# A change to a kernel

A Trainium2 kernel in Tile for eight cores. Each change is traced through the code before it is run; then its result is given, and at the end why.

## The inputs

From the reference program:

~~~python
kernel_name = 'mk_decoder_postln_d1_seqx_r4_0fdf3f'
~~~

The reference program's inputs, by name, type and shape, before any split over the cores:

~~~text
x: bfloat16 [8, 512, 256]
ctx_512: bfloat16 [8, 1024, 128]
L0_attn_W_qkv: bfloat16 [256, 3072]
L0_attn_RF: bfloat16 [16, 64, 64]
L0_attn_W_out: bfloat16 [1024, 256]
L0_attn_b_out: bfloat16 [256]
L0_xattn_Wk: bfloat16 [256, 256]
L0_xattn_bk: bfloat16 [256]
L0_xattn_Wq: bfloat16 [256, 256]
L0_xattn_bq: bfloat16 [256]
L0_xattn_Wv: bfloat16 [256, 256]
L0_xattn_bv: bfloat16 [256]
L0_xattn_Wck: bfloat16 [128, 256]
L0_xattn_bck: bfloat16 [256]
L0_xattn_Wcq: bfloat16 [256, 256]
L0_xattn_bcq: bfloat16 [256]
L0_xattn_Wcv: bfloat16 [128, 256]
L0_xattn_bcv: bfloat16 [256]
L0_xattn_Wp: bfloat16 [256, 256]
L0_xattn_bp: bfloat16 [256]
L0_ffn_gate_w: bfloat16 [8, 256]
L0_ffn_gate_b: bfloat16 [8]
L0_ffn_w1: bfloat16 [8, 1024, 256]
L0_ffn_b1: bfloat16 [8, 1024]
L0_ffn_w2: bfloat16 [8, 256, 1024]
L0_ffn_b2: bfloat16 [8, 256]
~~~

## The kernel

This version passes the check below. Parts that the changes do not touch are left out, as marked.

~~~python
from concourse import mybir
import concourse.bass as bass
from concourse.masks import make_identity
BF = mybir.dt.bfloat16
F32 = mybir.dt.float32
U32 = mybir.dt.uint32
I32 = mybir.dt.int32
ET = mybir.EngineType
AF = mybir.ActivationFunctionType
OP = mybir.AluOpType
AX = mybir.AxisListType
PSUM = bass.MemoryType.PSUM
def input_shard_spec():
    C = ("core_a", "core_b", "hbm")
    return {"x": (C, None, None), "ctx_512": (C, None, None)}
def kernel(tc, ins, outs):
    nc = tc.nc
# ... lines 18 to 23 stand in the diff
        tc.tile_pool(name="pp", bufs=8) as ppool,
        tc.tile_pool(name="sh", bufs=1) as shp,
        tc.tile_pool(name="psA", bufs=2, space=PSUM) as psA,
        tc.tile_pool(name="psF", bufs=2, space=PSUM) as psF,
        tc.tile_pool(name="psP", bufs=1, space=PSUM) as psP,
        tc.tile_pool(name="psB", bufs=1, space=PSUM) as psB,
    ):
        def ct(shape, dt=BF, name=None):
            return cp.tile(shape, dt, name=name)
        def big():
            return psA.tile([128, 1024], F32, name="big")
        def ff():
            return psF.tile([128, 512], F32, name="ff")
        def ffb():
            return psF.tile([128, 1024], BF, name="ffb", tag="ff")
        def sm():
            return psB.tile([128, 512], F32, name="sm")
        def smb():
            return psB.tile([128, 1024], BF, name="smb", tag="sm")
        warm = cp.tile([128, 512], BF, name="warm")
        V.memset(warm[:], 0.0)
        rfbd = cp.tile([128, 8, 128], BF, name="rfbd", tag="rf")
        V.memset(rfbd[:], 0.0)
        W = I["attn_W_qkv"]
        wkT = shp.tile([128, 8, 256], BF, name="wkT", tag="s0")
        wqT = shp.tile([128, 8, 256], BF, name="wqT", tag="s1")
        SY.dma_start_transpose(out=wkT[:], in_=W[:, 1024:2048])
        rf = I["attn_RF"].rearrange("(j t) d r -> t d j r", t=2)
        SY.dma_start(out=rfbd[0:64, :, 0:64], in_=rf[0])
        SY.dma_start(out=rfbd[64:128, :, 64:128], in_=rf[1])
        xT = ct([128, 2, 512], name="xT")
        SY.dma_start_transpose(out=xT[:], in_=I["x"][0])
        xtok = ct([128, 4, 256], name="xtok")
        SY.dma_start(out=xtok[:], in_=I["x"][0].rearrange("(t p) d -> p t d", p=128))
        SY.dma_start_transpose(out=wqT[:], in_=W[:, 0:1024])
        wva = shp.tile([128, 2, 1024], BF, name="wva", tag="s2")
        SY.dma_start(out=wva[:], in_=W.rearrange("(k p) n -> p k n", p=128)[:, :, 2048:3072])
        wout = shp.tile([128, 8, 256], BF, name="wout", tag="s3")
        SY.dma_start(out=wout[:], in_=I["attn_W_out"].rearrange("(j p) n -> p j n", p=128))
        ctxT = ct([128, 1024], name="ctxT")
        SY.dma_start_transpose(out=ctxT[:].rearrange("p (o n) -> p o n", o=1), in_=I["ctx_512"][0])
        def bcast_row(name, n=256):
            t = ct([128, n], name="bc_" + name)
            G.dma_start(out=t[:], in_=I[name][None, :].to_broadcast([128, n]))
            return t
        def wload(name, kk):
            t = ct([128, kk, 256], name="w_" + name)
            SY.dma_start(out=t[:], in_=I[name].rearrange("(k p) n -> p k n", p=128))
            return t
        wck_, wcv_ = wload("xattn_Wck", 1), wload("xattn_Wcv", 1)
        wq_, wcq_, wk_, wv_ = wload("xattn_Wq", 2), wload("xattn_Wcq", 2), wload("xattn_Wk", 2), wload("xattn_Wv", 2)
        wp_ = wload("xattn_Wp", 2)
        bout = bcast_row("attn_b_out")
        brow = cp.tile([1, 3, 16, 32], BF, name="brow", tag="brw")
        V.memset(brow[:], 0.0)
        for (nm, si, o) in (("bck", 2, 16), ("bq", 0, 0), ("bcq", 0, 16), ("bk", 1, 0)):
            G.dma_start(out=brow[0:1, si, :, o:o + 16], in_=I["xattn_" + nm].rearrange("(o h d) -> o h d", o=1, d=16))
        bcvB, bvB, bpB = bcast_row("xattn_bcv"), bcast_row("xattn_bv"), bcast_row("xattn_bp")
        hsel = ct([16, 8, 128], name="hsel")
        G.memset(hsel[:], 1.0)
        G.affine_select(out=hsel[:], in_=hsel[:], compare_op=OP.is_ge, fill=0.0, base=0,
                        pattern=[[128, 8], [1, 128]], channel_multiplier=-64)
        G.affine_select(out=hsel[:], in_=hsel[:], compare_op=OP.is_ge, fill=0.0, base=63,
                        pattern=[[-128, 8], [-1, 128]], channel_multiplier=64)
        ident = ct([128, 128], name="ident")
        make_identity(nc, ident[:])
        causal = ct([128, 2, 128], name="causal")
        V.memset(causal[:], 1.0)
        G.affine_select(out=causal[:], in_=causal[:], compare_op=OP.is_ge, fill=0.0, base=0,
                        pattern=[[0, 2], [1, 128]], channel_multiplier=-1)
        ones = ct([128, 16], name="ones")
        V.memset(ones[:], 1.0)
        cst = ct([128, 4], F32, name="cst")
        V.memset(cst[:, 0:1], -0.5)
        ltri = ct([128, 128], name="ltri")
        V.memset(ltri[:], 1.0)
        G.affine_select(out=ltri[:], in_=ltri[:], compare_op=OP.is_gt, fill=0.0, base=0,
                        pattern=[[1, 128]], channel_multiplier=-1)
        allone = ct([128, 128], name="allone")
        V.memset(allone[:], 1.0)
        iotaw = ct([128, 256], name="iotaw")
        G.iota(iotaw[:], pattern=[[1, 256]], base=0, channel_multiplier=0, allow_small_or_imprecise_dtypes=True)
        iota8 = ct([128, 8], F32, name="iota8")
        G.iota(iota8[:], pattern=[[1, 8]], base=0, channel_multiplier=0, allow_small_or_imprecise_dtypes=True)
        gbB = bcast_row("ffn_gate_b", 8)
        gw = ct([8, 256], name="gw")
        G.dma_start(out=gw[:], in_=I["ffn_gate_w"][:, :])
        b1r = cp.tile([8, 1024], BF, name="b1r", tag="brw")
        G.dma_start(out=b1r[:], in_=I["ffn_b1"][:, :])
        b2r = ct([8, 256], name="b2r")
        G.dma_start(out=b2r[:], in_=I["ffn_b2"][:, :])
        w1T, w2T = [None] * 8, [None] * 8
        def expert_loads():
            late = {5: ("s2", "s6"), 6: ("s3", "s4")}
            for e in range(8):
                if e in late:
                    w1T[e] = shp.tile([128, 2, 1024], BF, name="w1T%d" % e, tag=late[e][0])
                    w2T[e] = shp.tile([128, 8, 256], BF, name="w2T%d" % e, tag=late[e][1])
                elif e == 7:
                    wt7 = shp.tile([128, 2, 8, 256], BF, name="wt7", tag="s5")
                    w1T[e] = wt7[:, 0].rearrange("p (k a) b -> p k (a b)", k=2)
                    w2T[e] = wt7[:, 1]
                else:
                    w1T[e] = ct([128, 2, 1024], name="w1T%d" % e)
# ... lines 128 to 150 stand in the diff
                    T.matmul(ps[:, hf * 512:hf * 512 + 512], xT[:, kk, t * 128:t * 128 + 128],
                             wfk[:, kk, hf * 512:hf * 512 + 512], start=kk == 0, stop=kk == 1)
            if t % 2:
# ... lines 154 to 183 stand in the diff
                ps = ff()
                for u in range(m):
                    for kk in range(2):
                        T.matmul(ps[:, u * n:u * n + n], wfq[:, kk, (jj + u) * 128:(jj + u) * 128 + 128],
                                 xT[:, kk, lo:lo + n], start=kk == 0, stop=kk == 1)
                dst = phiq[:, jj:jj + m, lo:lo + n]
                src = ps[:, 0:m * n].rearrange("p (j n) -> p j n", j=m)
                if alt and (jj // m) % 2:
# ... lines 192 to 227 stand in the diff
        V.memset(wkp[:], 0.0)
        V.memset(wckp[:], 0.0)
        def hv(t):
            return t[:].rearrange("p k (h d) -> p (k h) d", d=16)
        G.tensor_copy(wckp[:, :, 16:32], hv(wck_))
# ... lines 233 to 245 stand in the diff
        KT = shp.tile([128, 4, 512], BF, name="KT", tag="s1")
        KCT = shp.tile([128, 4, 1024], BF, name="KCT", tag="kct")
        VC = ct([128, 8, 16, 32], name="VC")
        VA = ct([128, 4, 16, 32], name="VA")
        V.memset(VC[:], 0.0)
        V.memset(VA[:], 0.0)
        V.memset(VC[:, :, :, 16:17], 1.0)
        V.memset(VA[:, :, :, 16:17], 1.0)
        x2 = xb
        acc = xb
        x2h = cp.tile([128, 4, 256], BF, name="x2h", tag="rf")
        hTs = [ct([128, 8, 256], name="hT%d" % i) for i in range(2)]
        for h in hTs:
            G.memset(h[:], 0.0)
        xsT = ct([128, 2, 512], name="xsT")
# ... lines 261 to 291 stand in the diff
            mv = wk.tile([128, 2], F32, name="mv" + sx)
            V.bn_aggr(mv[:], st[:])
            rs = wk.tile([128, 2], F32, name="rs" + sx)
            G.tensor_scalar(rs[:, 0:1], mv[:, 1:2], 1e-5, None, OP.add)
            G.tensor_tensor(rs[:, 1:2], rs[:, 0:1], cst[:, 0:1], OP.pow)
            return mv[:, 0:1], rs[:, 1:2]
        def attn1_chunk(lo, n, alt):
            cyc = [0]
            def al(dt):
                cyc[0] += 1
                sh = [128, 512] if dt == F32 else [128, 1024]
                if alt and cyc[0] % 2:
                    return psA.tile(sh, dt, name="a1", tag="big")
                return psF.tile(sh, dt, name="a1f", tag="ff")
            nt = n // 128
            t0 = lo // 128
            m = 512 // n
            ps = al(F32)
            for t in range(nt):
                for j in range(8):
                    T.matmul(ps[:, t * 16 + 2 * j:t * 16 + 2 * j + 2], phiq[:, j, lo + t * 128:lo + t * 128 + 128], ks[:, j, :],
                             start=True, stop=True)
            w = 16 * nt
            nrm = wk.tile([128, 64], F32, name="nrm")
            V.tensor_scalar(nrm[:, 0:w], ps[:, 0:w], 1e-6, None, OP.add)
# ... lines 317 to 342 stand in the diff
                x1b = wk.tile([128, 256], BF, name="x1b")
                V.tensor_scalar(x1b[:], r[:], mu, rs, OP.subtract, OP.mult)
                x1f = wk.tile([128, 256], F32, name="x1f")
# ... lines 346 to 359 stand in the diff
                    for u in range(m):
                        g = gg + u
                        for kk in range(2):
                            T.matmul(ps[:, u * n:u * n + n], wt[:, kk].rearrange("p h z -> p (h z)")[:, g * 128:g * 128 + 128],
                                     x1T[:, kk, lo:lo + n], start=kk == 0, stop=kk == 1)
                    for u in range(m):
                        g = gg + u
                        if alt and gg % 4:
# ... lines 368 to 382 stand in the diff
                for (kt, q0, w) in items:
                    if tot + w > 512:
                        us.append((cur, tot))
                        cur, tot = [], 0
                    cur.append((kt, q0, w, tot))
                    tot += w
                us.append((cur, tot))
                return us
            cross = [(kt, 0, n) for kt in range(8)]
            self_ = [(kt, 0, n) for kt in range(d0)] + [(d0 + i, i * 128, n - i * 128) for i in range(nt)]
            todo = []
            for g in range(4):
                for u in pack(cross):
                    todo.append((g, 0, u))
                for u in pack(self_):
# ... lines 398 to 409 stand in the diff
                            T.matmul(sc[:, hI, off:off + w], K[p0:p0 + 32, g, kt * 128:kt * 128 + 128],
                                     Q[p0:p0 + 32, g, lo + q0:lo + q0 + w], start=True, stop=True)
                    p = ppool.tile([128, 2, 512], BF, name="P")
                    S.activation(p[:, :, 0:tot], sc[:, :, 0:tot], AF.Exp, scale=0.25)
                    if kind:
                        for (kt, q0, w, off) in items:
                            if kt >= d0:
                                G.tensor_tensor(p[:, :, off:off + 128], p[:, :, off:off + 128], causal[:], OP.mult)
                    P.append(p)
                return P
            def group_end(g, po):
                pt = smb()
                for qt in range(nt):
                    for s in range(2):
                        c0 = (qt * 2 + s) * 128
                        T.transpose(pt[:, c0:c0 + 128], po[:, s, qt * 128:qt * 128 + 128], ident[:])
# ... lines 426 to 429 left out
                for s in range(2):
                    V.tensor_tensor(yt[:, 0:nt, s], p5[:, :, s, :, 0:16], rc[:, 0:nt, s].to_broadcast([128, nt, 4, 16]), OP.mult)
                V.tensor_tensor(ysb[:, 0:nt, g * 64:g * 64 + 64].rearrange("p t (h d) -> p t h d", h=4),
                                yt[:, 0:nt, 0], yt[:, 0:nt, 1], OP.add)
            def pvs_(i, P):
                g, kind, (items, tot) = todo[i]
                if g not in pvt:
                    pvt[g] = psP.tile([128, 512], F32, name="pv")
                pv = pvt[g]
                vt = VA if kind else VC
                b = 256 * kind
                for (kt, q0, w, off) in items:
                    first, last = (kt == 0), (kt == (d0 + nt - 1 if kind else 7))
                    for hh in range(4):
                        T.matmul(pv[32 * hh:32 * hh + 32, b + q0:b + q0 + w], vt[:, kt, g * 4 + hh, :],
                                 P[hh // 2][:, hh % 2, off:off + w], start=first, stop=last, skip_group_check=True)
                if i + 1 == len(todo) or todo[i + 1][0] != g:
                    po = wk.tile([128, 2, 256], BF, name="pvo")
                    V.tensor_copy(po[:, :, 0:n], pv[:].rearrange("p (s m) -> p s m", s=2)[:, :, 0:n])
# ... lines 449 to 461 stand in the diff
            al_n = [0]
            def al(dt):
                al_n[0] += 1
                sh = [128, 512] if dt == F32 else [128, 1024]
                if tail and al_n[0] % 3:
                    return psA.tile(sh, dt, name="a2", tag="big")
                return psB.tile(sh, dt, name="a2s", tag="sm")
            pt = al(BF)
            for qt in range(nt):
                for kk in range(2):
                    c0 = (qt * 2 + kk) * 128
# ... lines 473 to 479 stand in the diff
                    T.matmul(ps[:, qt * 256:qt * 256 + 256], yT[:, qt * 2 + kk], wp_[:, kk, :], start=kk == 0, stop=kk == 1)
            xlos = []
            for qt in range(nt):
                t = d0 + qt
                r = wk.tile([128, 256], F32, name="r2")
                V.tensor_tensor(r[:], ps[:, qt * 256:qt * 256 + 256], x1p[:, t], OP.add)
                mu, rs = stats(r[:], "b")
                V.tensor_scalar(x2[:, t], r[:], mu, rs, OP.subtract, OP.mult)
                if tail:
                    S.copy(x2h[:, t], x2[:, t])
                else:
                    V.tensor_copy(x2h[:, t], x2[:, t])
# ... lines 492 to 500 stand in the diff
                    src = xlos[qt][:] if z else x2h[:, d0 + qt]
                    for kk in range(2):
                        c0 = (qt * 4 + z * 2 + kk) * 128
                        T.transpose(pt[:, c0:c0 + 128], src[:, kk * 128:kk * 128 + 128], ident[:])
            xhl = wk.tile([128, 8, 128], BF, name="xhl")
            if tail:
                S.copy(xhl[:, 0:4], pt[:, 0:512].rearrange("p (k n) -> p k n", k=4))
# ... lines 508 to 514 stand in the diff
                    T.matmul(ps[:, qt * 8:qt * 8 + 8], xhl[:, qt * 4 + z], gwT[:, z % 2, :], start=z == 0, stop=z == 3)
            lg = wk.tile([128, 2, 8], F32, name="lg")
            V.tensor_tensor(lg[:, 0:nt], ps[:, 0:8 * nt].rearrange("p (t e) -> p t e", t=nt), gbB[:].unsqueeze(1).to_broadcast([128, nt, 8]), OP.add)
            for qt in range(nt):
                m8 = wk.tile([128, 8], F32, name="m8")
                i8 = wk.tile([128, 8], U32, name="i8")
                V.max_with_indices(m8[:], i8[:], lg[:, qt])
                idf = wk.tile([128, 1], F32, name="idf")
# ... lines 523 to 542 stand in the diff
        def route_chunk(lo, n, R, al):
            nt = n // 128
            ol = R["ol"]
            ps = al(F32)
            for t in range(nt):
                mm = [(ltri, ol[:, t, 0:8])] + [(allone, ol[:, u, 0:8]) for u in range(t)] + [(allone, ol[:, u, 8:16]) for u in range(nt)]
                for i, (a, b) in enumerate(mm):
                    T.matmul(ps[:, t * 8:t * 8 + 8], a[:], b, start=i == 0, stop=i == len(mm) - 1)
            for t in range(nt):
                T.matmul(ps[0:1, 64:80], ones[:, 0:1], ol[:, t, :], start=t == 0, stop=t == nt - 1)
            ci = wk.tile([1, 16], I32, name="ci")
            V.tensor_scalar(ci[:, 0:8], ps[0:1, 64:72], 1.0, None, OP.max)
            V.tensor_copy(ci[:, 8:16], ps[0:1, 72:80])
            pm = wk.tile([128, 2, 8], F32, name="pm")
            V.tensor_tensor(pm[:, 0:nt], ps[:, 0:8 * nt].rearrange("p (t e) -> p t e", t=nt), ol[:, 0:nt, 0:8], OP.mult)
            pg = wk.tile([128, 2], F32, name="pg")
# ... lines 559 to 566 stand in the diff
            _, base = nc.values_load_multi_w_load_instructions(ci[0:1, 8:16], engines=[ET.DVE], min_val=0, max_val=n,
                                                               skip_runtime_bounds_check_because="a prefix sum of counts of n one-hot rows")
            R["base"] = base
            R["pe"], R["dve"], R["act"] = [], [], []
            for e in range(8):
                for eng, k in ((T, "pe"), (V, "dve")) + (((S, "act"),) if R["i"] else ()):
                    sr = eng.shape_register(b0 + e)
                    eng.move_shape([sr], [[(1, cnt[e])]])
                    R[k].append(sr)
            pt = al(BF)
            for t in range(nt):
                for b in range(nt):
# ... lines 579 to 585 stand in the diff
            for kk in range(2):
                for t in range(nt):
# ... lines 588 to 594 stand in the diff
                for hp in range(4 * half, 4 * half + 4, 2):
                    if tail and (hp // 2) % 2:
                        ps = psA.tile([128, 512], F32, name="fb", tag="big")
                    else:
                        ps = ff()
                    for u in range(2):
                        for kk in range(2):
                            T.matmul(ps[:, u * 256:u * 256 + n].shape_from_register(pe), w1T[e][:, kk, (hp + u) * 128:(hp + u) * 128 + 128],
                                     xs[:, kk, 0:n].shape_from_register(pe), start=kk == 0, stop=kk == 1)
                    for u in range(2):
                        hb = hp + u
                        if tail and (hp // 2) % 2:
                            S.activation(hT[:, hb, 0:n].shape_from_register(R["act"][e]), ps[:, u * 256:u * 256 + n].shape_from_register(R["act"][e]),
                                         AF.Relu, bias=b1T[:, hb, e:e + 1])
                        else:
                            V.tensor_scalar(hT[:, hb, 0:n].shape_from_register(dv), ps[:, u * 256:u * 256 + n].shape_from_register(dv),
                                            b1T[:, hb, e:e + 1], 0.0, OP.add, OP.max)
            def ystep(e):
                pe = R["pe"][e]
                hT = hTs[e % 2]
                ps = psA.tile([128, 512], F32, name="fy", tag="big") if tail else ff()
                for kk in range(2):
                    for hb in range(8):
                        o, i_ = ps[:, kk * 256:kk * 256 + n], hT[:, hb, 0:n]
                        if hb:
                            o, i_ = o.shape_from_register(pe), i_.shape_from_register(pe)
                        T.matmul(o, w2T[e][:, hb, kk * 128:kk * 128 + 128], i_, start=hb == 0, stop=hb == 7)
                V.tensor_copy(ysT[:, :, bass.ds(R["base"][e], n)], ps[:].rearrange("p (k n) -> p k n", k=2)[:, :, 0:n])
            for e in range(9):
                if e < 8:
# ... lines 625 to 635 stand in the diff
                    T.transpose(pt[:, b * 256 + kk * 128:b * 256 + kk * 128 + 128], ysT[:, kk, b * 128:b * 128 + 128], ident[:])
            ys = wk.tile([128, 2, 256], BF, name="ys")
            V.tensor_copy(ys[:, 0:nt], pt[:, 0:256 * nt].rearrange("p (b d) -> p b d", b=nt))
            for t in range(nt):
                ps = ff()
                for b in range(nt):
                    T.matmul(ps[:, 0:256], R["permT"][:, b, t * 128:t * 128 + 128], ys[:, b], start=b == 0, stop=b == nt - 1)
# ... lines 643 to 666 stand in the diff
        ev0 = shp.tile([128, 8, 512], BF, name="ev0", tag="s7")
        ev1 = shp.tile([128, 8, 512], BF, name="ev1", tag="kct")
        with tc.collective(replica_groups=[list(range(8))], shared_outs=[ev0[:], ev1[:]], sems=2) as cc:
            (ra, rb) = cc.sems
            cc.remote_dma_broadcast_einops(ev0[:], osb[:, 0:2].rearrange("p t d -> p (t d)"), remote_sem=ra, repeat="R p f -> S p R f")
            drain(ffn_chunk(*CH[1], R[1], True))
            cc.remote_dma_broadcast_einops(ev1[:], osb[:, 2:4].rearrange("p t d -> p (t d)"), remote_sem=rb, repeat="R p f -> S p R f")
            cc.wait_inc(ra, 16, acquire=[ev0[:]])
            cc.wait_inc(rb, 16, acquire=[ev1[:]])
        for c, ev in enumerate((ev0, ev1)):
            for b in range(8):
                (SY if b % 2 else S).dma_start(out=outs[0][b, 256 * c:256 * c + 256].rearrange("(t p) d -> p t d", p=128),
                                               in_=ev[:, b].rearrange("p (t d) -> p t d", t=2))
~~~

## The check

Each version is built for the chip and then run in the instruction-level simulator with its race detector on. The run must end, and the outputs must be finite and agree with the reference within bounds. A version can fail by a data race, a semaphore race, a deadlock, NaN or inf, wrong values, a read of memory that it has not written, or a refusal by the build. The simulator fills memory that was never written with NaN and refuses most reads of bytes that still belong to an earlier tile. Tile gives a tile its slot at its first write; tiles of one tag take their slots in the order in which the code first writes them, while other ready work may be reordered; a deadlock over slots is found when the kernel is built.

## Change 1, to the kernel above

~~~diff
--- before.py
+++ after.py
@@ -18,6 +18,7 @@
     I = {k.replace("L0_", ""): v for k, v in ins.items()}
     V, S, G, T, SY = nc.vector, nc.scalar, nc.gpsimd, nc.tensor, nc.sync
     CH = [(0, 256), (256, 256)]
+    DENSE = 1024
     with (
         tc.tile_pool(name="c", bufs=1) as cp,
         tc.tile_pool(name="w2", bufs=2) as wk,
@@ -128,23 +129,23 @@
                     w2T[e] = ct([128, 8, 256], name="w2T%d" % e)
                 SY.dma_start_transpose(out=w1T[e][:] if e < 7 else w1T[e], in_=I["ffn_w1"][e])
                 SY.dma_start_transpose(out=w2T[e][:] if e < 7 else w2T[e], in_=I["ffn_w2"][e])
-        ps = big()
-        for i in range(14):
-            T.matmul(ps[:, 0:512], warm[:, 0:128], warm[:, 0:512], start=True, stop=True)
-        def fuse(wT, nm, tag):
-            o = shp.tile([128, 2, 1024], BF, name=nm, tag=tag)
-            for kk in range(2):
-                ps = big()
-                for j in range(8):
-                    T.matmul(ps[:, j * 128:j * 128 + 128], wT[:, j, kk * 128:kk * 128 + 128], rfbd[:, j, :], start=True, stop=True)
-                if kk:
-                    V.tensor_copy(o[:, kk], ps[:])
-                else:
-                    S.copy(o[:, kk], ps[:])
-            return o
-        wfk = fuse(wkT, "wfk", "s4")
+        wfk = shp.tile([128, 2, 1024], BF, name="wfk", tag="s4")
+        wfq = shp.tile([128, 2, 1024], BF, name="wfq", tag="s6")
         phik = shp.tile([128, 4, 1024], BF, name="phik", tag="s5")
-        for t in range(4):
+        phiq = shp.tile([128, 8, 512], BF, name="phiq", tag="s7")
+        xb = ct([128, 4, 256], F32, name="xb")
+        ks = ct([128, 8, 2], name="ks")
+        V.memset(ks[:], 0.0)
+        kvbd = cp.tile([128, 8, 128], BF, name="kvbd", tag="kvbd")
+        V.memset(kvbd[:], 0.0)
+        def burn(ps, cols):
+            while cols > 0:
+                n = min(cols, 512)
+                T.matmul(ps[:, 0:n], warm[:, 0:128], warm[:, 0:n], start=True, stop=True)
+                cols -= n
+        def burn_pv(cols):
+            burn(psP.tile([128, 512], F32, name="bn", tag="pv"), cols)
+        def phik_tile(t):
             ps = big()
             for hf in range(2):
                 for kk in range(2):
@@ -154,30 +155,15 @@
                 V.tensor_scalar(phik[:, t], ps[:], 0.0, None, OP.max)
             else:
                 S.activation(phik[:, t], ps[:], AF.Relu)
-        wfq = fuse(wqT, "wfq", "s6")
-        xb = ct([128, 4, 256], F32, name="xb")
-        for t in range(4):
-            G.tensor_tensor(xb[:, t], xtok[:, t], bout[:], OP.add)
-        at = shp.tile([128, 2, 1024], BF, name="at", tag="s0")
-        for kk in range(2):
-            ps = big()
-            for hf in range(2):
-                for t in range(4):
-                    T.matmul(ps[:, hf * 512:hf * 512 + 512], xtok[:, t, kk * 128:kk * 128 + 128],
-                             phik[:, t, hf * 512:hf * 512 + 512], start=t == 0, stop=t == 3)
-            if kk:
-                V.tensor_copy(at[:, kk], ps[:])
+        def fuse_q(kk, hf):
+            ps = ff()
+            for u in range(4):
+                j = hf * 4 + u
+                T.matmul(ps[:, u * 128:u * 128 + 128], wqT[:, j, kk * 128:kk * 128 + 128], rfbd[:, j, :], start=True, stop=True)
+            if hf:
+                S.copy(wfq[:, kk, hf * 512:hf * 512 + 512], ps[:])
             else:
-                S.copy(at[:, kk], ps[:])
-        ps = sm()
-        for j in range(8):
-            for t in range(4):
-                T.matmul(ps[:, j:j + 1], phik[:, t, j * 128:j * 128 + 128], ones[:, 0:1], start=t == 0, stop=t == 3)
-        ks = ct([128, 8, 2], name="ks")
-        V.memset(ks[:], 0.0)
-        V.tensor_copy(ks[0:64, :, 0], ps[0:64, 0:8])
-        V.tensor_copy(ks[64:128, :, 1], ps[64:128, 0:8])
-        phiq = shp.tile([128, 8, 512], BF, name="phiq", tag="s7")
+                V.tensor_copy(wfq[:, kk, hf * 512:hf * 512 + 512], ps[:])
         def phiq_chunk(lo, n, alt):
             m = 512 // n
             for jj in range(0, 8, m):
@@ -192,36 +178,111 @@
                     S.activation(dst, src, AF.Relu)
                 else:
                     V.tensor_scalar(dst, src, 0.0, None, OP.max)
-                yield 1
-        for _ in phiq_chunk(*CH[0], True):
-            pass
-        kvbd = cp.tile([128, 8, 128], BF, name="kvbd", tag="kvbd")
-        V.memset(kvbd[:], 0.0)
-        for jj in range(2):
-            ps = big()
-            for u in range(4):
-                j = jj * 4 + u
-                for kk in range(2):
-                    T.matmul(ps[:, u * 128:u * 128 + 128], wva[:, kk, j * 128:j * 128 + 128], at[:, kk, j * 128:j * 128 + 128],
-                             start=kk == 0, stop=kk == 1)
-            pv3 = ps[:, 0:512].rearrange("p (j r) -> p j r", j=4)
-            for q in range(2):
-                dst, src = kvbd[64 * q:64 * q + 64, jj * 4:jj * 4 + 4, 64 * q:64 * q + 64], pv3[64 * q:64 * q + 64, :, 64 * q:64 * q + 64]
-                if jj:
-                    V.tensor_copy(dst, src)
+                yield 1024
+        def kct_unit(g, hf, ps, act):
+            T.matmul(ps[:], wckp[:].rearrange("p h z -> p (h z)")[:, g * 128:g * 128 + 128],
+                     ctxT[:, hf * 512:hf * 512 + 512], start=True, stop=True)
+            if act:
+                S.activation(KCT[:, g, hf * 512:hf * 512 + 512], ps[:], AF.Identity, bias=bcol[:, 2, g:g + 1])
+            else:
+                V.tensor_scalar(KCT[:, g, hf * 512:hf * 512 + 512], ps[:], bcol[:, 2, g:g + 1], None, OP.add)
+        def vc_unit(k2, ps):
+            for u in range(2):
+                T.matmul(ps[:, u * 256:u * 256 + 256], ctxT[:, (k2 * 2 + u) * 128:(k2 * 2 + u) * 128 + 128], wcv_[:, 0, :], start=True, stop=True)
+            V.tensor_tensor(VC[:, k2 * 2:k2 * 2 + 2, :, 0:16], ps[:].rearrange("p (u h d) -> p u h d", u=2, d=16),
+                            bcvB[:].rearrange("p (h d) -> p h d", d=16).unsqueeze(1).to_broadcast([128, 2, 16, 16]), OP.add)
+        def pvb():
+            return psP.tile([128, 512], F32, name="pvx", tag="pv")
+        def start_phase():
+            for kk in range(2):
+                ps = big()
+                for j in range(8):
+                    T.matmul(ps[:, j * 128:j * 128 + 128], wkT[:, j, kk * 128:kk * 128 + 128], rfbd[:, j, :], start=True, stop=True)
+                if kk:
+                    V.tensor_copy(wfk[:, kk], ps[:])
                 else:
-                    S.copy(dst, src)
-        Gm = shp.tile([128, 8, 256], BF, name="Gm", tag="s2")
-        for jj in range(2):
-            ps = big()
-            for u in range(4):
-                j = jj * 4 + u
-                T.matmul(ps[:, u * 256:u * 256 + 256], kvbd[:, j, :], wout[:, j, :], start=True, stop=True)
-            src = ps[:].rearrange("p (j n) -> p j n", j=4)
-            if jj:
-                V.tensor_copy(Gm[:, 4:8], src)
-            else:
-                S.copy(Gm[:, 0:4], src)
+                    S.copy(wfk[:, kk], ps[:])
+            for t in range(4):
+                G.tensor_tensor(xb[:, t], xtok[:, t], bout[:], OP.add)
+            burn_pv(1024)
+            phik_tile(0)
+            phik_tile(1)
+            fuse_q(0, 0)
+            fuse_q(0, 1)
+            phik_tile(2)
+            fuse_q(1, 0)
+            fuse_q(1, 1)
+            phik_tile(3)
+            bias_cols()
+            kct_unit(0, 0, pvb(), True)
+            fq = phiq_chunk(*CH[0], True)
+            next(fq)
+            next(fq)
+            at = shp.tile([128, 2, 1024], BF, name="at", tag="s0")
+            for kk in range(2):
+                ps = big()
+                for hf in range(2):
+                    for t in range(4):
+                        T.matmul(ps[:, hf * 512:hf * 512 + 512], xtok[:, t, kk * 128:kk * 128 + 128],
+                                 phik[:, t, hf * 512:hf * 512 + 512], start=t == 0, stop=t == 3)
+                if kk:
+                    V.tensor_copy(at[:, kk], ps[:])
+                else:
+                    S.copy(at[:, kk], ps[:])
+                next(fq)
+            drain(fq)
+            ps = sm()
+            for j in range(8):
+                for t in range(4):
+                    T.matmul(ps[:, j:j + 1], phik[:, t, j * 128:j * 128 + 128], ones[:, 0:1], start=t == 0, stop=t == 3)
+            V.tensor_copy(ks[0:64, :, 0], ps[0:64, 0:8])
+            V.tensor_copy(ks[64:128, :, 1], ps[64:128, 0:8])
+            kct_unit(0, 1, pvb(), True)
+            for jj in range(2):
+                ps = big()
+                for u in range(4):
+                    j = jj * 4 + u
+                    for kk in range(2):
+                        T.matmul(ps[:, u * 128:u * 128 + 128], wva[:, kk, j * 128:j * 128 + 128], at[:, kk, j * 128:j * 128 + 128],
+                                 start=kk == 0, stop=kk == 1)
+                pv3 = ps[:, 0:512].rearrange("p (j r) -> p j r", j=4)
+                for q in range(2):
+                    dst, src = kvbd[64 * q:64 * q + 64, jj * 4:jj * 4 + 4, 64 * q:64 * q + 64], pv3[64 * q:64 * q + 64, :, 64 * q:64 * q + 64]
+                    if jj:
+                        V.tensor_copy(dst, src)
+                    else:
+                        S.copy(dst, src)
+            f0 = attn1_chunk(*CH[0], True)
+            next(f0)
+            vc_unit(0, pvb())
+            Gm = shp.tile([128, 8, 256], BF, name="Gm", tag="s2")
+            gm.append(Gm)
+            for jj in range(2):
+                ps = big()
+                for u in range(4):
+                    j = jj * 4 + u
+                    T.matmul(ps[:, u * 256:u * 256 + 256], kvbd[:, j, :], wout[:, j, :], start=True, stop=True)
+                src = ps[:].rearrange("p (j n) -> p j n", j=4)
+                S.copy(Gm[:, jj * 4:jj * 4 + 4], src)
+                if jj == 0:
+                    next(f0)
+                    next(f0)
+            f3 = phiq_chunk(*CH[1], True)
+            for i in range(4):
+                next(f0)
+            next(f0)
+            next(f0)
+            for k2 in range(1, 4):
+                vc_unit(k2, pvb())
+                next(f3)
+            next(f3)
+            next(f0)
+            next(f0)
+            next(f0)
+            drain(f3)
+            burn_pv(1024)
+            drain(f0)
+        gm = []
         wqq = ct([128, 2, 16, 32], name="wqq")
         wkp = ct([128, 2, 16, 32], name="wkp")
         wckp = ct([128, 16, 32], name="wckp")
@@ -233,13 +294,6 @@
         G.tensor_copy(wqq[:].rearrange("p k h z -> p (k h) z")[:, :, 0:16], hv(wq_))
         G.tensor_copy(wqq[:].rearrange("p k h z -> p (k h) z")[:, :, 16:32], hv(wcq_))
         G.tensor_copy(wkp[:].rearrange("p k h z -> p (k h) z")[:, :, 0:16], hv(wk_))
-        ps = sm()
-        for si in range(3):
-            for g in range(4):
-                T.matmul(ps[:, si * 4 + g:si * 4 + g + 1], brow[0:1, si].rearrange("o h z -> o (h z)")[:, g * 128:g * 128 + 128],
-                         ones[0:1, 0:1], start=True, stop=True)
-        bcol = ct([128, 3, 4], F32, name="bcol")
-        V.tensor_copy(bcol[:], ps[:, 0:12].rearrange("p (s g) -> p s g", s=3))
         x1p = ct([128, 4, 256], F32, name="x1p")
         x1T = ct([128, 2, 512], name="x1T")
         QT = shp.tile([128, 4, 512], BF, name="QT", tag="s0")
@@ -261,31 +315,27 @@
         G.memset(xsT[:], 0.0)
         ysT = ct([128, 2, 512], name="ysT")
         osb = cp.tile([128, 4, 256], BF, name="osb", tag="kvbd")
-        for g in range(4):
-            for hf in range(2):
-                ps = psP.tile([128, 512], F32, name="kc", tag="pv")
-                T.matmul(ps[:], wckp[:].rearrange("p h z -> p (h z)")[:, g * 128:g * 128 + 128],
-                         ctxT[:, hf * 512:hf * 512 + 512], start=True, stop=True)
-                if hf:
-                    V.tensor_scalar(KCT[:, g, 512:1024], ps[:], bcol[:, 2, g:g + 1], None, OP.add)
-                else:
-                    S.activation(KCT[:, g, 0:512], ps[:], AF.Identity, bias=bcol[:, 2, g:g + 1])
-        for k2 in range(4):
-            ps = psP.tile([128, 512], F32, name="vc", tag="pv")
-            for u in range(2):
-                T.matmul(ps[:, u * 256:u * 256 + 256], ctxT[:, (k2 * 2 + u) * 128:(k2 * 2 + u) * 128 + 128], wcv_[:, 0, :], start=True, stop=True)
-            for u in range(2):
-                V.tensor_tensor(VC[:, k2 * 2 + u, :, 0:16], ps[:, u * 256:u * 256 + 256].rearrange("p (h d) -> p h d", d=16),
-                                bcvB[:].rearrange("p (h d) -> p h d", d=16), OP.add)
-        ps = smb()
-        for kk in range(2):
-            T.transpose(ps[:, kk * 8:kk * 8 + 8], gw[:, kk * 128:kk * 128 + 128], ident[0:8, 0:8])
-        for hb in range(8):
-            T.transpose(ps[:, 16 + hb * 8:16 + hb * 8 + 8], b1r[:, hb * 128:hb * 128 + 128], ident[0:8, 0:8])
         gwT = ct([128, 2, 8], name="gwT")
-        V.tensor_copy(gwT[:], ps[:, 0:16].rearrange("p (k e) -> p k e", k=2))
         b1T = ct([128, 8, 8], F32, name="b1T")
-        V.tensor_copy(b1T[:], ps[:, 16:80].rearrange("p (k e) -> p k e", k=8))
+        bcol = ct([128, 3, 4], F32, name="bcol")
+        def bias_cols():
+            ps = sm()
+            for si in range(3):
+                for g in range(4):
+                    T.matmul(ps[:, si * 4 + g:si * 4 + g + 1], brow[0:1, si].rearrange("o h z -> o (h z)")[:, g * 128:g * 128 + 128],
+                             ones[0:1, 0:1], start=True, stop=True)
+            V.tensor_copy(bcol[:], ps[:, 0:12].rearrange("p (s g) -> p s g", s=3))
+        def gate_cols():
+            ps = smb()
+            for kk in range(2):
+                T.transpose(ps[:, kk * 8:kk * 8 + 8], gw[:, kk * 128:kk * 128 + 128], ident[0:8, 0:8])
+            for hb in range(8):
+                T.transpose(ps[:, 16 + hb * 8:16 + hb * 8 + 8], b1r[:, hb * 128:hb * 128 + 128], ident[0:8, 0:8])
+            V.tensor_copy(gwT[:], ps[:, 0:16].rearrange("p (k e) -> p k e", k=2))
+            V.tensor_copy(b1T[:], ps[:, 16:80].rearrange("p (k e) -> p k e", k=8))
+        def drain(g):
+            for _ in g:
+                pass
         def stats(r, sx):
             st = wk.tile([128, 6], F32, name="st" + sx)
             V.bn_stats(st[:], r)
@@ -317,26 +367,26 @@
             recb = wk.tile([128, 64], BF, name="recb")
             with nc.allow_low_precision("normaliser reciprocal rounded to bf16 as a matmul operand"):
                 V.reciprocal(recb[:, 0:w], nrm[:, 0:w])
-            yield 1
-            yield 1
+            yield 0
+            yield 0
             pt = al(BF)
             for t in range(nt):
                 T.transpose(pt[0:16, t * 128:t * 128 + 128], recb[:, t * 16:t * 16 + 16], ident[:])
             recT = wk.tile([16, 512], BF, name="recT")
             V.tensor_copy(recT[:, 0:n], pt[0:16, 0:n])
-            yield 1
+            yield 0
             for jj in range(0, 8, m):
                 ps = al(F32)
                 for u in range(m):
                     T.matmul(ps[:, u * n:u * n + n], hsel[:, jj + u, :], recT[:, 0:n], start=True, stop=True)
                 V.tensor_tensor(phiq[:, jj:jj + m, lo:lo + n], phiq[:, jj:jj + m, lo:lo + n],
                                 ps[:, 0:m * n].rearrange("p (j n) -> p j n", j=m), OP.mult)
-                yield 1
+                yield 0
             x1bs = []
             for t in range(t0, t0 + nt):
                 ps = al(F32)
                 for j in range(8):
-                    T.matmul(ps[:, 0:256], phiq[:, j, t * 128:t * 128 + 128], Gm[:, j, :], start=j == 0, stop=j == 7)
+                    T.matmul(ps[:, 0:256], phiq[:, j, t * 128:t * 128 + 128], gm[0][:, j, :], start=j == 0, stop=j == 7)
                 r = wk.tile([128, 256], F32, name="r1")
                 V.tensor_tensor(r[:], ps[:, 0:256], xb[:, t], OP.add)
                 mu, rs = stats(r[:], "a")
@@ -346,14 +396,14 @@
                 G.tensor_scalar(x1f[:], r[:], mu, rs, OP.subtract, OP.mult)
                 G.tensor_tensor(x1p[:, t], x1f[:], bpB[:], OP.add)
                 x1bs.append(x1b)
-                yield 1
-            yield 1
+                yield 2048
+            yield 0
             for t in range(t0, t0 + nt):
                 pt = al(BF)
                 for kk in range(2):
                     T.transpose(pt[:, kk * 128:kk * 128 + 128], x1bs[t - t0][:, kk * 128:kk * 128 + 128], ident[:])
                 V.tensor_copy(x1T[:, :, t * 128:t * 128 + 128], pt[:, 0:256].rearrange("p (k n) -> p k n", k=2))
-            yield 1
+            yield 0
             for (dst, wt, si) in ((QT, wqq, 0), (KT, wkp, 1)):
                 for gg in range(0, 4, m):
                     ps = al(F32)
@@ -368,15 +418,15 @@
                             S.activation(dst[:, g, lo:lo + n], ps[:, u * n:u * n + n], AF.Identity, bias=bcol[:, si, g:g + 1])
                         else:
                             V.tensor_scalar(dst[:, g, lo:lo + n], ps[:, u * n:u * n + n], bcol[:, si, g:g + 1], None, OP.add)
-                    yield 1
+                    yield 1024
             for t in range(t0, t0 + nt):
                 ps = al(F32)
                 for kk in range(2):
                     T.matmul(ps[:, 0:256], x1T[:, kk, t * 128:t * 128 + 128], wv_[:, kk, :], start=kk == 0, stop=kk == 1)
                 V.tensor_tensor(VA[:, t, :, 0:16], ps[:, 0:256].rearrange("p (h d) -> p h d", d=16),
                                 bvB[:].rearrange("p (h d) -> p h d", d=16), OP.add)
-                yield 1
-        def attn2_chunk(lo, n, Qs, Ks, Qc, Kc, fill, ysb):
+                yield 0
+        def attn2_chunk(lo, n, Qs, Ks, Qc, Kc, fill, ysb, steps):
             d0, nt = lo // 128, n // 128
             def pack(items):
                 us, cur, tot = [], [], 0
@@ -398,12 +448,14 @@
                     todo.append((g, 1, u))
             pvt = {}
             late = []
-            def scores(i):
+            def scores(i, need):
                 g, kind, (items, tot) = todo[i]
                 Q, K = (Qs, Ks) if kind else (Qc, Kc)
                 P = []
                 for pr in range(2):
                     sc = psA.tile([128, 2, 512], F32, name="sc", tag="big")
+                    if pr == 0 and need > 0:
+                        burn(sc[:].rearrange("p h n -> p (h n)"), need)
                     for (kt, q0, w, off) in items:
                         for hI in range(2):
                             p0 = (pr * 2 + hI) * 32
@@ -449,13 +501,15 @@
                     late.append((g, po))
             Ps = {}
             for i in range(len(todo) + 2):
+                got = 0
+                for _ in range(steps):
+                    got += next(fill, 0)
                 if i < len(todo):
-                    Ps[i] = scores(i)
+                    Ps[i] = scores(i, DENSE - got)
                 if late:
                     group_end(*late.pop())
                 if i >= 2:
                     pvs_(i - 2, Ps.pop(i - 2))
-                next(fill, 0)
             group_end(*late.pop())
         def post_attn2(lo, n, ysb, route, tail):
             d0, nt = lo // 128, n // 128
@@ -473,7 +527,7 @@
                     T.transpose(pt[:, c0:c0 + 128], ysb[:, qt, kk * 128:kk * 128 + 128], ident[:])
             yT = wk.tile([128, 4, 128], BF, name="yT")
             V.tensor_copy(yT[:, 0:2 * nt], pt[:, 0:256 * nt].rearrange("p (k n) -> p k n", k=2 * nt))
-            yield 1
+            yield 200
             ps = al(F32)
             for qt in range(nt):
                 for kk in range(2):
@@ -492,9 +546,9 @@
                 xlo = wk.tile([128, 256], BF, name="xlo")
                 V.tensor_tensor(xlo[:], x2[:, t], x2h[:, t], OP.subtract)
                 xlos.append(xlo)
-            yield 1
-            yield 1
-            yield 1
+            yield 200
+            yield 200
+            yield 200
             pt = al(BF)
             for qt in range(nt):
                 for z in range(2):
@@ -508,7 +562,7 @@
                 V.tensor_copy(xhl[:, 4:4 * nt], pt[:, 512:512 * nt].rearrange("p (k n) -> p k n", k=4 * nt - 4))
             else:
                 V.tensor_copy(xhl[:, 0:4 * nt], pt[:, 0:512 * nt].rearrange("p (k n) -> p k n", k=4 * nt))
-            yield 1
+            yield 200
             ps = al(F32)
             for qt in range(nt):
                 for z in range(4):
@@ -523,20 +577,20 @@
                 V.tensor_copy(idf[:], i8[:, 0:1])
                 V.tensor_scalar(route["ol"][:, qt, 0:8], iota8[:], idf[:], None, OP.is_equal)
                 V.tensor_scalar(route["ol"][:, qt, 8:16], iota8[:], idf[:], None, OP.is_gt)
-            yield 1
-            yield 1
+            yield 200
+            yield 200
             yield from route_chunk(lo, n, route, al)
             pt = al(BF)
             for qt in range(nt):
                 T.transpose(pt[0:8, qt * 128:qt * 128 + 128], route["ol"][:, qt, 0:8], ident[:])
             ohT = wk.tile([8, 256], BF, name="ohT")
             V.tensor_copy(ohT[:, 0:n], pt[0:8, 0:n])
-            yield 1
+            yield 200
             ps = al(F32)
             for qt in range(nt):
                 T.matmul(ps[:, qt * 256:qt * 256 + 256], ohT[:, qt * 128:qt * 128 + 128], b2r[:], start=True, stop=True)
             V.tensor_tensor(acc[:, d0:d0 + nt], ps[:, 0:256 * nt].rearrange("p (t d) -> p t d", t=nt), x2[:, d0:d0 + nt], OP.add)
-            yield 1
+            yield 200
         def new_route(i):
             return {"i": i, "ol": ct([128, 2, 16], name="ol%d" % i), "perm": ct([128, 2, 256], name="perm%d" % i),
                     "permT": ct([128, 2, 256], name="permT%d" % i)}
@@ -559,8 +613,8 @@
             V.tensor_reduce(pg[:, 0:nt], pm[:, 0:nt], AX.X, OP.add)
             for t in range(nt):
                 V.tensor_scalar(R["perm"][:, t, 0:n], iotaw[:, 0:n], pg[:, t:t + 1], None, OP.is_equal)
-            yield 1
-            yield 1
+            yield 200
+            yield 200
             b0 = R["i"] * 8
             _, cnt = nc.values_load_multi_w_load_instructions(ci[0:1, 0:8], engines=[ET.PE, ET.DVE] + ([ET.Activation] if R["i"] else []), min_val=1, max_val=n,
                                                               skip_runtime_bounds_check_because="a count of at most n one-hot rows, floored at 1")
@@ -579,7 +633,7 @@
                     T.transpose(pt[:, b * 256 + t * 128:b * 256 + t * 128 + 128], R["perm"][:, t, b * 128:b * 128 + 128], ident[:])
             for b in range(nt):
                 V.tensor_copy(R["permT"][:, b, 0:n], pt[:, b * 256:b * 256 + n])
-            yield 1
+            yield 200
         def ffn_chunk(lo, n, R, tail):
             t0, nt = lo // 128, n // 128
             ps = ff()
@@ -588,7 +642,7 @@
                     T.matmul(ps[:, kk * 256:kk * 256 + n], x2h[:, t0 + t, kk * 128:kk * 128 + 128], R["perm"][:, t, 0:n],
                              start=t == 0, stop=t == nt - 1)
             V.tensor_copy(xsT[:, :, 0:n], ps[:].rearrange("p (k n) -> p k n", k=2)[:, :, 0:n])
-            yield 1
+            yield 200
             def hstep(e, half, xs):
                 pe, dv = R["pe"][e], R["dve"][e]
                 hT = hTs[e % 2]
@@ -625,11 +679,11 @@
                     xs = wk.tile([128, 2, 256], BF, name="xs")
                     V.tensor_copy(xs[:, :, 0:n], xsT[:, :, bass.ds(R["base"][e], n)])
                     hstep(e, 0, xs)
-                    yield 1
+                    yield 200
                     hstep(e, 1, xs)
                 if e:
                     ystep(e - 1)
-                yield 1
+                yield 200
             pt = ffb()
             for b in range(nt):
                 for kk in range(2):
@@ -643,24 +697,28 @@
                 V.tensor_tensor(acc[:, t0 + t], ps[:, 0:256], acc[:, t0 + t], OP.add)
                 mu, rs = stats(acc[:, t0 + t], "c")
                 V.tensor_scalar(osb[:, t0 + t], acc[:, t0 + t], mu, rs, OP.subtract, OP.mult)
-                yield 1
-        def drain(g):
-            for _ in g:
-                pass
+                yield 200
         expert_loads()
-        drain(attn1_chunk(*CH[0], True))
-        drain(phiq_chunk(*CH[1], False))
         R = [new_route(0), new_route(1)]
         ysbs = [wk.tile([128, 2, 256], BF, name="ysb") for _ in range(2)]
         with tc.manual_schedule(engines={ET.PE}):
-            f1 = attn1_chunk(*CH[1], False)
-            attn2_chunk(*CH[0], QT, KT, QT, KCT, f1, ysbs[0])
+            burn(big(), 512 * 14)
+            start_phase()
+            gate_cols()
+            def fill1():
+                for g in range(1, 4):
+                    kct_unit(g, 0, ff(), False)
+                    kct_unit(g, 1, ff(), False)
+                    yield 1024
+                yield from attn1_chunk(*CH[1], False)
+            f1 = fill1()
+            attn2_chunk(*CH[0], QT, KT, QT, KCT, f1, ysbs[0], 1)
             drain(f1)
             def fill2():
                 yield from post_attn2(*CH[0], ysbs[0], R[0], False)
                 yield from ffn_chunk(*CH[0], R[0], False)
             f2 = fill2()
-            attn2_chunk(*CH[1], QT, KT, QT, KCT, f2, ysbs[1])
+            attn2_chunk(*CH[1], QT, KT, QT, KCT, f2, ysbs[1], 2)
             for _ in post_attn2(*CH[1], ysbs[1], R[1], True):
                 next(f2, 0)
             drain(f2)
~~~

### Trace

1. The diff, hunk by hunk.
 - `DENSE = 1024` is added.
 - The inline `fuse` blocks go. `wfk` (tag s4), `wfq` (s6), `phik` (s5) and `phiq` (s7) become bare `shp.tile` calls; `xb`, `ks`, `kvbd` move up; `burn`, `burn_pv` (tag pv), `phik_tile` and `fuse_q` (tag ff) become functions.
 - `phiq_chunk` yields 1024; `kct_unit`, `vc_unit`, `pvb` and the large `start_phase` are added. The last creates `at` (s0) and `Gm` (s2) and pushes `Gm` into `gm`.
 - `bcol`, `gwT`, `b1T` work moves into `bias_cols` and `gate_cols`; `drain` moves up.
 - `attn1_chunk` reads `gm[0]`, and yields carry column counts.
 - `attn2_chunk` takes `steps`; `scores` may burn into `sc`.
 - `post_attn2`, `route_chunk`, `ffn_chunk`: yield values only.
 - Bottom: the first `attn1_chunk` and second `phiq_chunk` drains go; `start_phase()` runs inside `tc.manual_schedule`, after `expert_loads()`; `fill1` is added.

2. Names. `start_phase` uses `gm`, `bias_cols`, `drain`, `attn1_chunk`, `KCT`, `VC`, all closures bound before the call at the bottom. `gm = []` stands just after the function, and `gm.append(Gm)` precedes the first read of `gm[0]`. No unbound name results.

3. Generator counts for `f0 = attn1_chunk(0, 256, True)`: m = 2, nt = 2. The first `next` ends after `recb`. Two more inside the `jj == 0` branch reach the end of `recT`. Four more run jj = 0, 2, 4, 6 of the normaliser product. The next two run the `Gm` matmuls for t = 0 and 1. Is `Gm[:, 4:8]` written in code by then? The `jj = 1` copy precedes those four, so yes. `fq` has 4 yields: two early, two in the `kk` loop. `f3` gets 3 + 1, then a drain. The trips fit.

4. Does anything read before its writer? `VC` is memset to 0 and its ones column to 1 in code before `start_phase`; `vc_unit` fills columns 0:16. `wckp` is memset and filled on columns 16:32 before `kct_unit`. `bias_cols()` comes before `kct_unit(0, 0, ...)`, which reads `bcol`. `KCT` groups 1 to 3 come from `fill1`. At n = 256 each cross group packs 8 items of 256 columns, two per unit, so 4 units per group plus the self units. Unit i = 0 already advances `fill1` to group 1, i = 1 to group 2, i = 2 to group 3, all before group 1 is scored. Closed.

5. Burns. `burn(sc..., need)` with need = 1024 issues two matmuls of 512 columns, both on `[:, 0:512]`, with `start=True`. The later score matmuls also use `start=True`, so TensorE overwrites; the Trainium skill states that matmuls start and complete in program order, so the burn cannot land over the scores. `warm` is memset to 0, and the burn output is never read. The `bn` tile in tag pv is written only, and is released after its own matmuls. That holds.

6. Now the slots of `shp`, bufs=1, where the code order of first writes has changed. The question: do the experts' tiles still come after the tiles they share tags with? `expert_loads` contains `late = {5: ("s2", "s6"), 6: ("s3", "s4")}` and, for e == 7, `wt7` with tag s5. Its writes are `SY.dma_start_transpose(out=w1T[e]...)` and the same for `w2T[e]`, issued in the call itself.

7. In the old code, `fuse(wkT, "wfk", "s4")`, the `phik` loop, `fuse(wqT, "wfq", "s6")` and the `Gm` copies stood above `expert_loads()`. Order on s4: `wfk`, then `w2T6`. On s5: `phik`, then `wt7`. On s6: `wfq`, then `w2T5`. On s2: `wva`, `Gm`, `w1T5`.

8. In the new code the `shp.tile` calls for `wfk`, `wfq` and `phik` remain above, but a slot is given at the first write. The first write of `wfk` is `S.copy(wfk[:, kk], ps[:])` for kk = 0 in `start_phase`. For `phik` it is `S.activation(phik[:, t], ...)` in `phik_tile(0)`; for `wfq` the copy in `fuse_q(0, 0)`; for `Gm` the `S.copy(Gm[:, ...])`. All four run when `start_phase()` is called, below `expert_loads()`. So the order is now:
 - s4: `w2T6`, then `wfk`.
 - s5: `wt7`, then `phik`.
 - s6: `w2T5`, then `wfq`.
 - s2: `wva`, `w1T5`, `Gm`.

9. Following s4: the DMA into `w2T6` reads only DRAM, and the s4 slot has no earlier owner, so nothing but the queue stands before it. It takes the one slot. `w2T6` is released only after its last reader, `ystep(6)`, whose matmuls read `w2T[e][:, hb, ...]`, in `ffn_chunk` for both chunks. The FFN needs `x2h` and `R["perm"]`, from `post_attn2`, which needs `ysb`, which needs the exponentials of scores on `QT`, which comes from `x1T`, then from `phiq` and `Gm`, then from `phik`, whose matmuls read `wfk[:, kk, ...]`. So `wfk` waits for `w2T6` to be released, and `w2T6` waits for work that consumes `wfk`. With bufs=1 there is no second slot. The cycle closes.

10. Could reordering save it? Tiles of one tag are first written in code order, so `wfk` cannot overtake `w2T6`; other ready work moving about does not change the order inside a tag. PE is manually ordered as well: the `phik_tile(0)` matmuls lie before every FFN matmul on its queue, so PE itself blocks. s5 has the same cycle through `wt7` and `phik`, s6 through `w2T5` and `wfq`, and s2 through `w1T5` and `Gm` (there `w1T5` additionally waits for `wva`'s readers in `start_phase`).

11. Other tags, briefly. s0 runs `wkT`, `at`, `QT` and s1 runs `wqT`, `KT`, each in use order. s7 is `phiq` then `ev0`, kct is `KCT` then `ev1`, rf is `rfbd` then `x2h`. brw is `brow` then `b1r`; `bias_cols` reads `brow` without needing `b1r`, so `b1r` simply waits. None of these adds a cycle.

12. Weighing: the arithmetic, the bias columns and the burns close on printed lines. The slot cycle on s4, s5, s6 and s2 depends on no timing, and arises while slots are being assigned, so it comes before anything that could be simulated. The forecast is a deadlock over slots found at the build.

Verdict before the run: it deadlocks (chance of passing: 3 in 100).

### Result

The version deadlocked.

~~~text
concourse.bass_interp.DeadlockException: Deadlock detected!
Tile b1r_195 (needed by I-196, InstDMACopy from kernel.py::113) is waiting for a slot of tag 'brw' of pool 'c' (bufs=1); all of that tag's slots are held by brow_154.
Tile w1T5_260 (needed by I-262, InstDmaTransposeAnt from kernel.py::130) is waiting for a slot of tag 's2' of pool 'sh' (bufs=1); all of that tag's slots are held by wva_132.
Tile w1T6_264 (needed by I-266, InstDmaTransposeAnt from kernel.py::130) is waiting for a slot of tag 's3' of pool 'sh' (bufs=1); all of that tag's slots are held by wout_134.
Tile wfk_199 (needed by I-305, InstTensorCopy from kernel.py::204) is waiting for a slot of tag 's4' of pool 'sh' (bufs=1); all of that tag's slots are held by w2T6_265.
If the tiles on a line above must be live at the same time, raise bufs= for their tag or give some of them another tag.
Core 0, ins I-324, InstMatmult from kernel.py::152 deadlocked waiting for instruction I-305, InstTensorCopy from kernel.py::204 to complete in instruction I-324
Core 0, ins I-325, InstMatmult from kernel.py::152 deadlocked waiting for instruction I-315, InstTensorCopy from kernel.py::202 to complete in instruction I-325
Core 0, ins I-325, InstMatmult from kernel.py::152 deadlocked waiting for instruction I-324, InstMatmult from kernel.py::152 to start in instruction I-325
Core 0, ins I-326, InstMatmult from kernel.py::152 deadlocked waiting for instruction I-305, InstTensorCopy from kernel.py::204 to complete in instruction I-326
Core 0, ins I-326, InstMatmult from kernel.py::152 deadlocked waiting for instruction I-325, InstMatmult from kernel.py::152 to start in instruction I-326
Core 0, ins I-327, InstMatmult from kernel.py::152 deadlocked waiting for instruction I-315, InstTensorCopy from kernel.py::202 to complete in instruction I-327
Core 0, ins I-328, InstActivation from kernel.py::157 deadlocked waiting for instruction I-327, InstMatmult from kernel.py::152 to complete in instruction I-328
[cut]
~~~

## Trying a fix

Steps 8 and 9 found this fault: the message shows wfk_199 (I-305) waiting for s4, held by w2T6_265, with matmul I-324 behind it. The cut text names no s5 or s6 wait; moving the one expert_loads() call restores the order on s2, s4, s5 and s6.

~~~diff
--- before.py
+++ after.py
@@ -699,5 +699,4 @@
                 V.tensor_scalar(osb[:, t0 + t], acc[:, t0 + t], mu, rs, OP.subtract, OP.mult)
                 yield 200
-        expert_loads()
         R = [new_route(0), new_route(1)]
         ysbs = [wk.tile([128, 2, 256], BF, name="ysb") for _ in range(2)]
@@ -705,4 +704,5 @@
             burn(big(), 512 * 14)
             start_phase()
+            expert_loads()
             gate_cols()
             def fill1():
~~~

With the call below start_phase(), wfk, phik, wfq and Gm are first written before w2T6, wt7, w2T5 and w1T5. All expert loads still precede ffn_chunk in code. Tile sizes and tags stay the same, so no space is added. The generator trips fit. The remaining risk is a fault the deadlock hid, chiefly in the burns into score tiles or the new Tensor engine order; it seems small. Chance of passing: 87 in 100.

The patched version passed the check.

The run confirms that moving the one `expert_loads()` call suffices; the patched version was not run on a chip. It cures the fault and keeps the rest of the change. `b1r` is still requested ahead of `brow`'s readers, so that wait was harmless. Given up is the early place in code of experts 0 to 4, whose tiles share no tag; moving only experts 5, 6 and 7 is another place to mend, untested.

## Why change 1 failed

The deciding rule comes from the stated check: a tag's tiles are first written in code order, and the pool "sh" has bufs=1, so a tile needed early cannot pass one that is released late.

The kernel before the change called `expert_loads()` at the same spot. Its inline `fuse`, `phik` and `Gm` code ran earlier, and that alone protected the order.

On a chip. The build stops while the instructions are being ordered, so no program exists and nothing reaches a chip.

The trace in hindsight. Steps 8 and 9 decided it: first writes counted from the call of `start_phase()`, then `w2T6` followed to its last reader. Both steps hold.

The same order on s5, s6 and s2, which steps 8 and 10 name, follows from the code, but no run shows those cycles closing; the printed part of the message reports `w1T5` behind `wva` on s2. The patched version has none of them, since all of `start_phase` precedes the loads.

No step follows s3, where `w1T6` waits for `wout`; the change leaves that order as it was, and `wout` is read only by matmuls that depend on `wfk`, so the wait is a consequence, not a cause. Step 11's wait of `b1r` on `brow` is a consequence too: the patched version keeps that order and passes. The pass also supports the generator counts and the burns of steps 3 to 5.

To carry over. When inline code moves into a function called later, list for each tag with fewer slots than tiles the order of first writes at the call sites, not of the `tile()` calls, and check that no tile must wait for a slot held by tiles whose own readers depend on it.
